# A change to a kernel

A Trainium2 kernel in Tile for eight cores. Each change is traced through the code before it is run; then its result is given, and at the end why.

## The inputs

From the reference program:

~~~python
kernel_name = 'mk_adaln_d1_jaxref_r8_d82fc0'
~~~

The reference program's inputs, by name, type and shape, before any split over the cores:

~~~text
L0_attn_x: bfloat16 [8, 1024, 128]
L0_attn_W1: bfloat16 [128, 128]
L0_attn_b1: bfloat16 [128]
L0_attn_W2: bfloat16 [128, 16]
L0_attn_b2: bfloat16 [16]
L0_attn_W3: bfloat16 [128, 16]
L0_attn_b3: bfloat16 [16]
L0_attn_Wl1: bfloat16 [128, 128]
L0_attn_bl1: bfloat16 [128]
L0_attn_Wl2: bfloat16 [128, 128]
L0_attn_bl2: bfloat16 [128]
L0_attn_Wf1: bfloat16 [256, 128]
L0_attn_bf1: bfloat16 [128]
L0_attn_Wf2: bfloat16 [128, 128]
L0_attn_bf2: bfloat16 [128]
L0_attn_state_init: bfloat16 [1, 128, 16]
L0_attn_A: bfloat16 [128, 16]
L0_ffn_W1: bfloat16 [8, 128, 512]
L0_ffn_b1: bfloat16 [8, 512]
L0_ffn_W2: bfloat16 [8, 512, 128]
L0_ffn_b2: bfloat16 [8, 128]
L0_ffn_Wr: bfloat16 [128, 8]
L0_ffn_br: bfloat16 [8]
L0_c: bfloat16 [8, 128]
L0_wmod: bfloat16 [128, 768]
~~~

## The kernel

This version passes the check below.

~~~python
from concourse import bass, mybir
BF = mybir.dt.bfloat16
F16 = mybir.dt.float16
F32 = mybir.dt.float32
I32 = mybir.dt.int32
ACT = mybir.ActivationFunctionType
ALU = mybir.AluOpType
AX = mybir.AxisListType
ET = mybir.EngineType
NJ = 4
T = NJ * 128
TH = T // 2
POOL_PAIRS = ((0, 1, 2, 3, 4, 5, 6), (0, 1, 2, 3, 4, 5, 6, 7))
OUTS = {q: (q - 3,) for q in range(3, 19)}
OUTS[9], OUTS[10] = (6, 7), ()
NB = 11
def input_shard_spec():
    m = ("core_a", "core_b", "hbm")
    return {"L0_attn_x": (m, None, None), "L0_c": (m, None)}
def run(gen):
    while True:
        try:
            next(gen)
        except StopIteration as e:
            return e.value
def weave(main, fill, ratio, skip=0):
    res = [None, None]
    alive = [True, True]
    def step(k, g):
        if alive[k]:
            try:
                next(g)
            except StopIteration as e:
                res[k], alive[k] = e.value, False
    n, acc = 0, 0.0
    while alive[0]:
        step(0, main)
        n += 1
        if n > skip:
            acc += ratio
            while acc >= 1:
                step(1, fill)
                acc -= 1
    while alive[1]:
        step(1, fill)
    return res
def kernel(tc, ins, outs):
    nc = tc.nc
    out = outs[0]
    V, S, G, PE = nc.vector, nc.scalar, nc.gpsimd, nc.tensor
    P = lambda k: ins["L0_attn_" + k]
    F = lambda k: ins["L0_ffn_" + k]
    from contextlib import ExitStack
    with ExitStack() as st:
        cp = st.enter_context(tc.sbuf_pool(name="const", bufs=1))
        wp = st.enter_context(tc.sbuf_pool(name="work", bufs=2))
        pp = st.enter_context(tc.psum_pool(name="ps", bufs=1))
        st.enter_context(tc.manual_schedule(engines={ET.PE, ET.Activation, ET.DVE, ET.Pool, ET.SP}))
        def mm_tile(dt=F32, name="mm"):
            return pp.tile([128, 512], dt, name=name, tag="mm", bufs=3)
        def load(name, ap, shape, eng, dt=BF):
            t = cp.tile(shape, dt, name="w_" + name)
            eng.dma_start(out=t[:], in_=ap)
            return t
        colh = cp.tile([128, 6], BF, name="colh")
        nc.scalar.dma_start(out=colh[:, 0:1], in_=ins["L0_c"][:, :].rearrange("o k -> k o"))
        S.preload_act_table_set("natural_log_exp_and_others")
        xt_ = cp.tile([128, 8, 128], BF, name="x_in")
        xv = P("x")[0, :, :].rearrange("(p j) d -> p j d", j=8)
        nc.sync.dma_start(out=xt_[:, 0:4, :], in_=xv[:, 0:4, :])
        wmod = load("wmod", ins["L0_wmod"][:, :], [128, 768], nc.sync)
        Wl1 = load("Wl1", P("Wl1")[:, :], [128, 128], nc.sync)
        W1a = load("W1a", P("W1")[:, :], [128, 128], nc.sync)
        Wf2 = load("Wf2", P("Wf2")[:, :], [128, 128], nc.sync)
        Wl2 = load("Wl2", P("Wl2")[:, :], [128, 128], nc.sync)
        Wf1 = load("Wf1", P("Wf1")[:, :].rearrange("(a k) h -> k a h", a=2), [128, 2, 128], nc.sync)
        nc.sync.dma_start(out=xt_[:, 4:8, :], in_=xv[:, 4:8, :])
        io_f = cp.tile([128, 128], F32, name="io_f")
        G.iota(io_f[:], [[1, 128]], base=0, channel_multiplier=-1, allow_small_or_imprecise_dtypes=True)
        for i, k in ((1, "bl1"), (2, "bl2"), (3, "bf1"), (5, "b1")):
            nc.gpsimd.dma_start(out=colh[:, i:i + 1], in_=P(k)[:].unsqueeze(1))
        A = load("A", P("A")[:, :], [128, 16], nc.gpsimd)
        nc.gpsimd.dma_start(out=colh[:, 4:5], in_=P("bf2")[:].unsqueeze(1))
        Ar = load("Ar", P("A")[:, :].rearrange("(c e) n -> c (e n)", e=8), [16, 128], nc.gpsimd)
        h0r = load("h0", P("state_init")[0, :, :].rearrange("(c e) n -> c (e n)", e=8), [16, 128], nc.gpsimd)
        W3a = load("W3a", P("W3")[:, :], [128, 16], nc.gpsimd)
        W2a = load("W2a", P("W2")[:, :], [128, 16], nc.gpsimd)
        rows = cp.tile([2, 128], BF, name="rows")
        for i, k in enumerate(("b2", "b3")):
            nc.sync.dma_start(
                out=rows[i:i + 1, :].rearrange("o (a n) -> o a n", a=8),
                in_=P(k)[:].unsqueeze(0).unsqueeze(0).to_broadcast([1, 8, 16]))
        Wr = load("Wr", F("Wr")[:, :], [128, 8], nc.sync)
        br = load("br", F("br")[:].unsqueeze(0).to_broadcast([128, 8]), [128, 8], nc.sync)
        b1p = cp.tile([128, 512], BF, name="b1p")
        b2p = cp.tile([128, 128], BF, name="b2p")
        warm = cp.tile([128, 512], F16, name="warm")
        V.memset(warm[:], 0.0)
        eps = cp.tile([128, 1], F32, name="eps")
        V.memset(eps[:], 1e-5)
        identb = cp.tile([128, 128], BF, name="identb")
        V.tensor_scalar(identb[:], io_f[:], 0.0, None, op0=ALU.is_equal)
        ident = cp.tile([128, 128], F16, name="ident")
        V.tensor_scalar(ident[:], io_f[:], 0.0, None, op0=ALU.is_equal)
        eighth = cp.tile([128, 128], F16, name="eighth")
        V.memset(eighth[:], 0.125)
        wps = pp.tile([128, 512], F32, name="wps", tag="po", bufs=1)
        def heat(n):
            for _ in range(n):
                PE.matmul(wps[:], lhsT=warm[:, 0:128], rhs=warm[:], start=True, stop=True)
        io_j = cp.tile([128, 8], F32, name="io_j")
        G.iota(io_j[:], [[-16, 8]], base=0, channel_multiplier=1, allow_small_or_imprecise_dtypes=True)
        rev8 = cp.tile([128, 8], F32, name="rev8")
        G.iota(rev8[:], [[-1, 8]], base=8, channel_multiplier=0, allow_small_or_imprecise_dtypes=True)
        rev_p = cp.tile([128, 1], F32, name="rev_p")
        G.iota(rev_p[:], [[0, 1]], base=8, channel_multiplier=-1, allow_small_or_imprecise_dtypes=True)
        ones = cp.tile([128, 128], F16, name="ones")
        upper = cp.tile([128, 128], F16, name="upper")
        Lc = cp.tile([8, 2, 8], F16, name="Lc")
        io512 = cp.tile([128, T], F16, name="io512")
        slotid = cp.tile([128, NB], F32, name="slotid")
        iob = cp.tile([8, 3], F32, name="iob")
        iob128 = cp.tile([8, 3], F32, name="iob128")
        ioe = cp.tile([8, 8], F32, name="ioe")
        pidx = cp.tile([8, 1], F32, name="pidx")
        h2s = [cp.tile([128, T + 128], F16, name=f"h2s{i}") for i in range(2)]
        W1t = cp.tile([128, 8, 512], F16, name="W1t")
        fold = cp.tile([128, 128], F16, name="fold")
        sel = cp.tile([128, 8, 128], F16, name="sel")
        last = cp.tile([128, 1], F32, name="last")
        def consts_sort():
            def iota(ap, pat, base, cm):
                G.iota(ap, pat, base=base, channel_multiplier=cm, allow_small_or_imprecise_dtypes=True)
            lf = cp.tile([8, 2, 8], F32, name="lf")
            iota(lf[:], [[1, 2], [1, 8]], 0, -1)
            iota(io512[:], [[1, T]], 0, 0)
            iota(slotid[:], [[128, NB]], -1024, 1)
            iota(iob[:], [[1, 3]], 0, 0)
            iota(iob128[:], [[128, 3]], 128, 0)
            iota(ioe[:], [[1, 8]], 0, 0)
            iota(pidx[:], [[0, 1]], 0, 1)
            G.memset(ones[:], 1.0)
            for t in h2s:
                G.memset(t[:, T:T + 128], 0.0)
            io_p = cp.tile([128, 1], F32, name="io_p")
            iota(io_p[:], [[0, 1]], 0, 1)
            G.memset(sel[:], 0.0)
            G.tensor_copy(sel[:, :, 127:128], identb[:, 0:8].unsqueeze(2))
            V.tensor_scalar(last[:], io_p[:], 127.0, None, op0=ALU.is_equal)
            V.tensor_scalar(fold[:], ident[:], last[:], cb1, op0=ALU.subtract, op1=ALU.mult)
            V.tensor_copy(fold[:, 127:128], sb)
            V.tensor_scalar(Lc[:], lf[:], 0.0, None, op0=ALU.is_gt)
            V.tensor_scalar(upper[:], io_f[:], 0.0, None, op0=ALU.is_gt)
        def ln_stats(src, tag):
            bs = wp.tile([128, NJ, 6], F32, name="bs" + tag, tag="bs")
            mv = wp.tile([128, NJ, 2], F32, name="mv" + tag, tag="mv")
            for j in range(NJ):
                V.bn_stats(bs[:, j, :], src[:, j, :])
            for j in range(NJ):
                V.bn_aggr(mv[:, j, :], bs[:, j, :])
            return mv
        def ln_rstd(mv, tag):
            r = wp.tile([128, NJ], F32, name="r" + tag, tag="ln_r")
            lv = wp.tile([128, NJ], F32, name="lv" + tag, tag="lv")
            S.activation(lv[:], mv[:, :, 1], ACT.Ln, bias=eps[:])
            S.activation(r[:], lv[:], ACT.Exp, scale=-0.5)
            return r
        def ln_rstd_v(mv, tag):
            v = wp.tile([128, NJ], F32, name="v" + tag, tag="ln_v")
            V.tensor_scalar(v[:], mv[:, :, 1], 1e-5, None, op0=ALU.add)
            yi = wp.tile([128, NJ], I32, name="yi" + tag, tag="ln_yi")
            V.tensor_scalar(yi[:], v[:].bitcast(I32), 1, None, op0=ALU.logical_shift_right)
            V.tensor_scalar(yi[:], yi[:], -1.0, float(0x5F3759DF), op0=ALU.mult, op1=ALU.add)
            y = yi[:].bitcast(F32)
            t = wp.tile([128, NJ], F32, name="t" + tag, tag="ln_t")
            u = wp.tile([128, NJ], F32, name="u" + tag, tag="ln_u")
            r = wp.tile([128, NJ], F32, name="r" + tag, tag="ln_r")
            for src, dst, a, c in ((y, u, 1.0, -3.0), (u[:], r, 1 / 16, -0.75)):
                V.scalar_tensor_tensor(t[:], src, a, v[:], op0=ALU.mult, op1=ALU.mult)
                V.tensor_tensor(t[:], t[:], src, op=ALU.mult)
                V.scalar_tensor_tensor(dst[:], t[:], c, src, op0=ALU.add, op1=ALU.mult)
            return r
        def ln_apply(src, dst, mv, r, j):
            V.tensor_scalar(dst[:, j, :], src[:, j, :], mv[:, j, 0:1], r[:, j:j + 1],
                            op0=ALU.subtract, op1=ALU.mult)
        HV = [slice(0, TH), slice(TH, T)]
        class Ps:
            def __init__(self, split, dt=F32):
                self.t = [mm_tile(dt)]
                if split:
                    self.t.append(pp.tile([128, T], dt, name="z2", tag="z", bufs=4))
                self.parts = HV if split else [slice(0, T)]
            def items(self):
                return [(k, t[:, 0:h.stop - h.start], h) for k, (t, h) in enumerate(zip(self.t, self.parts))]
        def evac(dst, ps, bias, relu):
            for k, t, h in ps.items():
                if k == 1:
                    S.activation(dst[:, h], t, ACT.Relu if relu else ACT.Identity, bias=bias)
                elif relu:
                    V.tensor_scalar(dst[:, h], t, bias, 0.0, op0=ALU.add, op1=ALU.max)
                else:
                    V.tensor_scalar(dst[:, h], t, bias, None, op0=ALU.add)
        def mm(ps, lhsT, rhs, start=True, stop=True):
            for k, t, h in ps.items():
                PE.matmul(t, lhsT=lhsT, rhs=rhs[:, h], start=start, stop=stop)
        heat(9)
        xi0 = xt_[:, 0:NJ, :]
        col = cp.tile([128, 8], F32, name="col")
        V.tensor_copy(col[:, 0:1], colh[:, 0:1])
        cc, bl1, bl2, bf1, bf2, b1r = [col[:, i:i + 1] for i in range(6)]
        ce = cp.tile([128, 1], F32, name="ce")
        V.tensor_scalar(ce[:], cc, -1.0, 80.0, op0=ALU.mult, op1=ALU.min)
        S.activation(ce[:], ce[:], ACT.Exp)
        mvA = ln_stats(xi0, "a0")
        rA = ln_rstd(mvA, "a0")
        S.preload_act_table_set("exp_and_others")
        V.tensor_scalar(ce[:], ce[:], 1.0, None, op0=ALU.add)
        V.reciprocal(ce[:], ce[:])
        silu = cp.tile([128, 128], F16, name="silu")
        V.tensor_tensor(silu[:], ce[:].to_broadcast([128, 128]), cc.to_broadcast([128, 128]), op=ALU.mult)
        mps = mm_tile(F32, "mps")
        for k, m in enumerate((0, 1, 3, 4)):
            PE.matmul(mps[:, k:k + 1], lhsT=wmod[:, m * 128:(m + 1) * 128], rhs=silu[:, 0:1], start=True, stop=True,
                      skip_group_check=True)
        gps = mm_tile(F32, "gps")
        PE.matmul(gps[:, 0:128], lhsT=silu[:], rhs=wmod[:, 256:384], start=True, stop=True, skip_group_check=True)
        PE.matmul(gps[:, 128:256], lhsT=silu[:], rhs=wmod[:, 640:768], start=True, stop=True, skip_group_check=True)
        xnA = wp.tile([128, NJ, 128], F16, name="xnA", tag="xn")
        for j in range(NJ):
            ln_apply(xi0, xnA, mvA, rA, j)
        tpA = Ps(True, F16)
        for j in range(NJ):
            PE.transpose(tpA.t[j // 2][:, (j % 2) * 128:(j % 2) * 128 + 128], xnA[:, j, :], ident[:])
        modc = cp.tile([128, 2, 2], F32, name="modc")
        V.tensor_copy(modc[:, :, 0], mps[:, 0:4:2])
        V.tensor_scalar(modc[:, :, 1], mps[:, 1:4:2], 1.0, None, op0=ALU.add)
        sa, ca1, sb, cb1 = modc[:, 0, 0:1], modc[:, 0, 1:2], modc[:, 1, 0:1], modc[:, 1, 1:2]
        wT = mm_tile(BF, "wT")
        PE.transpose(wT[:, 0:128], Wf2[:], identb[:])
        Wf2T = cp.tile([128, 128], BF, name="Wf2T")
        W21 = cp.tile([128, 128], F16, name="W21")
        gs0 = cp.tile([128, 256], F32, name="gs0")
        b1c = cp.tile([128, 1], F32, name="b1c")
        gg = cp.tile([128, 256], F32, name="gg")
        ga_bc, gb_bc = gg[:, 0:128], gg[:, 128:256]
        diag_ga = cp.tile([128, 128], F16, name="diag_ga")
        H = cp.tile([128, 2, 16, 8], F16, name="H")
        sgn = cp.tile([128, 2, 16], F32, name="sgn")
        Zn = cp.tile([128, 128, 16], BF, name="Zn")
        Znf = Zn[:].rearrange("k j n -> k (j n)")
        W2rep = cp.tile([128, 128], BF, name="W2rep")
        W3rep = cp.tile([128, 128], BF, name="W3rep")
        na = cp.tile([128, 16], BF, name="na")
        def consts_z():
            a1 = cp.tile([128, 16], BF, name="a1")
            G.tensor_scalar(a1[:], A[:], 0.0, 2.0, op0=ALU.is_lt, op1=ALU.mult)
            G.tensor_scalar(a1[:], a1[:], -1.0, None, op0=ALU.add)
            G.tensor_tensor(na[:], a1[:], A[:], op=ALU.mult)
            for q in range(4):
                sl = slice(q * 32, q * 32 + 32)
                G.tensor_tensor(Zn[:, sl, :], identb[:, sl].unsqueeze(2).to_broadcast([128, 32, 16]),
                                na[:].unsqueeze(1).to_broadcast([128, 32, 16]), op=ALU.mult)
        def consts_w():
            G.tensor_copy(W3rep[:].rearrange("k (a n) -> k a n", a=8), W3a[:].unsqueeze(1).to_broadcast([128, 8, 16]))
            G.tensor_copy(W2rep[:].rearrange("k (a n) -> k a n", a=8), W2a[:].unsqueeze(1).to_broadcast([128, 8, 16]))
        rowc = cp.tile([128, 34], F32, name="rowc")
        b2c, b3c = rowc[:, 32:33], rowc[:, 33:34]
        def consts_p():
            cps = mm_tile(BF, "cps")
            PE.transpose(cps[:, 0:16], Ar[:], identb[0:16, 0:16])
            PE.transpose(cps[:, 16:32], h0r[:], identb[0:16, 0:16])
            PE.transpose(cps[:, 32:34], rows[:], identb[0:2, 0:2])
            S.activation(rowc[:], cps[:, 0:34], ACT.Copy)
        def consts_v():
            gsg = cp.tile([128, 256], F32, name="gsg")
            V.tensor_scalar(gsg[:], gs0[:], 0.0, 2.0, op0=ALU.is_ge, op1=ALU.mult)
            gab = cp.tile([128, 256], F32, name="gab")
            V.scalar_tensor_tensor(gab[:], gsg[:], -1.0, gs0[:], op0=ALU.add, op1=ALU.mult)
            V.tensor_scalar(gab[:], gab[:], 0.25, None, op0=ALU.max)
            V.scalar_tensor_tensor(gg[:], gsg[:], -1.0, gab[:], op0=ALU.add, op1=ALU.mult)
        def consts_g():
            G.tensor_scalar(sgn[:, 0, :], rowc[:, 0:16], 0.0, None, op0=ALU.is_ge)
            G.tensor_scalar(sgn[:, 1, :], rowc[:, 0:16], 0.0, None, op0=ALU.is_lt)
            mj0 = cp.tile([128, 8], F32, name="mj0")
            G.tensor_scalar(mj0[:], io_j[:], 0.0, None, op0=ALU.is_ge)
            maskj = cp.tile([128, 8], F32, name="maskj")
            G.tensor_scalar(maskj[:], io_j[:], 15.0, None, op0=ALU.is_le)
            G.tensor_tensor(maskj[:], maskj[:], mj0[:], op=ALU.mult)
            G.tensor_tensor(diag_ga[:], ident[:], ga_bc, op=ALU.mult)
            Hm = cp.tile([128, 16, 8], F32, name="Hm")
            G.tensor_tensor(Hm[:], rowc[:, 16:32].unsqueeze(2).to_broadcast([128, 16, 8]),
                            maskj[:].unsqueeze(1).to_broadcast([128, 16, 8]), op=ALU.mult)
            G.tensor_tensor(Hm[:], Hm[:], ga_bc.rearrange("p (c j) -> p c j", c=16), op=ALU.mult)
            G.tensor_tensor(H[:], Hm[:].unsqueeze(1).to_broadcast([128, 2, 16, 8]),
                            sgn[:].unsqueeze(3).to_broadcast([128, 2, 16, 8]), op=ALU.mult)
        def modulate(dst, tp, scale, bias):
            for k, t, h in tp.items():
                if k == 1:
                    S.activation(dst[:, h], t, ACT.Identity, bias=bias, scale=scale)
                else:
                    V.tensor_scalar(dst[:, h], t, scale, bias, op0=ALU.mult, op1=ALU.add)
        def front(i, box, tp, split, table, hooks=(), side=None):
            hT = wp.tile([128, T], F16, name="hT")
            modulate(hT, tp, ca1, sa)
            if split:
                V.tensor_copy(col[:, 1:6], colh[:, 1:6])
                S.activation(Wf2T[:], wT[:, 0:128], ACT.Copy)
                S.activation(gs0[:], gps[:, 0:256], ACT.Copy)
            yield
            ps = Ps(split)
            mm(ps, Wl1[:], hT)
            psf = Ps(split)
            mm(psf, Wf1[:, 0, :], hT, True, False)
            l1 = wp.tile([128, T], F16, name="l1")
            evac(l1, ps, bl1, True)
            yield
            ps = Ps(split)
            mm(ps, Wl2[:], l1)
            l2 = wp.tile([128, T], F16, name="l2")
            if table:
                for k, t, h in ps.items():
                    S.activation(l2[:, h], t, ACT.Tanh, bias=bl2)
                S.preload_act_table_set("natural_log_exp_and_others")
            else:
                yt = wp.tile([128, T], F32, name="yt")
                V.tensor_scalar(yt[:], ps.t[0][:], bl2, 40.0, op0=ALU.add, op1=ALU.min)
                yield
                next(side)
                yield
                S.activation(yt[:], yt[:], ACT.Exp, scale=2.0)
                S.activation(yt[:], yt[:], ACT.Ln, bias=1.0)
                yield
                S.activation(yt[:], yt[:], ACT.Exp, scale=-1.0)
                V.tensor_scalar(l2[:], yt[:], -2.0, 1.0, op0=ALU.mult, op1=ALU.add)
            for hook in hooks:
                hook()
            if split:
                w21 = mm_tile(F32, "w21")
                PE.matmul(w21[:, 0:128], lhsT=Wf2T[:], rhs=W1a[:], start=True, stop=True)
                b21 = mm_tile(F32, "b21")
                PE.matmul(b21[:, 0:1], lhsT=W1a[:], rhs=colh[:, 4:5], start=True, stop=True)
                V.tensor_copy(W21[:], w21[:, 0:128])
                V.tensor_tensor(b1c[:], b21[:, 0:1], b1r, op=ALU.add)
            yield
            mm(psf, Wf1[:, 1, :], l2, False, True)
            f1 = wp.tile([128, T], F16, name="f1")
            evac(f1, psf, bf1, True)
            yield
            ps = Ps(split)
            mm(ps, W21[:], f1)
            yc = wp.tile([128, T], F32, name="yc")
            ex = wp.tile([128, T], F32, name="ex")
            de = wp.tile([128, T], F16, name="de")
            for k, t, h in ps.items():
                V.tensor_scalar(yc[:, h], t, b1c[:], 30.0, op0=ALU.add, op1=ALU.min)
            if not split:
                yield
                next(side)
                yield
            for k, t, h in ps.items():
                S.activation(ex[:, h], yc[:, h], ACT.Exp)
            for k, t, h in ps.items():
                S.activation(yc[:, h], ex[:, h], ACT.Ln, bias=1.0)
            psx = mm_tile(F32, "psx")
            PE.matmul(psx[:], lhsT=Wf2[:], rhs=f1[:], start=True, stop=True)
            if not split:
                yield
            for k, t, h in ps.items():
                V.scalar_tensor_tensor(de[:, h], t, b1c[:], yc[:, h], op0=ALU.add, op1=ALU.max)
            xt = wp.tile([128, T], F16, name="xt")
            if split:
                S.activation(xt[:], psx[:], ACT.Identity, bias=bf2)
            else:
                V.tensor_scalar(xt[:], psx[:], bf2, None, op0=ALU.add)
            box["f"][i] = (de, xt)
            yield
        def front_c(i, box):
            de, xt = box["f"][i]
            psc = mm_tile(F32, "psc")
            PE.matmul(psc[:], lhsT=W3rep[:], rhs=xt[:], start=True, stop=True)
            Cr = box["C"][i] = wp.tile([128, T], F16, name="Cr")
            V.tensor_scalar(Cr[:], psc[:], b3c, None, op0=ALU.add)
        def front_q(i, box):
            de, xt = box["f"][i]
            psb = mm_tile(F32, "psb")
            PE.matmul(psb[:], lhsT=W2rep[:], rhs=xt[:], start=True, stop=True)
            CB = wp.tile([128, T], F16, name="CB")
            V.scalar_tensor_tensor(CB[:], psb[:], b2c, box["C"][i][:], op0=ALU.add, op1=ALU.mult)
            q = wp.tile([128, T], F16, name="q")
            V.tensor_tensor(q[:], xt[:], de[:], op=ALU.mult)
            yield
            pcb = mm_tile(F32, "pcb")
            PE.matmul(pcb[:], lhsT=eighth[:], rhs=CB[:], start=True, stop=True)
            qc = box["q"][i] = wp.tile([128, T], F16, name="qc")
            V.tensor_tensor(qc[:], pcb[:], q[:], op=ALU.mult)
            yield
        def attention(box):
            po, Es, gcs = {}, {}, {}
            def outs_(q):
                i, p = divmod(q, 8)
                if p == 0:
                    po[i] = pp.tile([128, NJ, 128], F32, name="po", tag="po", bufs=1)
                for k in range(2):
                    for s in range(2):
                        c = p * 2 + s
                        for j in range(NJ):
                            PE.matmul(po[i][:, j, c * 8:(c + 1) * 8], lhsT=gcs[q][k][:, s, j * 128:(j + 1) * 128],
                                      rhs=H[:, k, c, :], start=(c == 0 and j == 0 and k == 0), stop=False,
                                      skip_group_check=True)
                if p == 7:
                    for j in range(NJ):
                        PE.matmul(po[i][:, j, :], lhsT=box["q"][i][:, j * 128:(j + 1) * 128], rhs=diag_ga[:],
                                  start=False, stop=True, skip_group_check=True)
                    box["po"][i] = po[i]
            zs = {}
            def z_(q):
                i, p = divmod(q, 8)
                for s in range(2):
                    c = p * 2 + s
                    z = pp.tile([128, T], F32, name="z", tag="z", bufs=4)
                    PE.matmul(z[:], lhsT=Znf[:, c * 128:(c + 1) * 128], rhs=box["f"][i][0][:], start=True, stop=True)
                    zs[c + 16 * i] = z
            def weigh(q, k, src):
                i, p = divmod(q, 8)
                gc = wp.tile([128, 2, T], F16, name=f"gc{k}", bufs=5)
                eng = G if k == 0 and p in POOL_PAIRS[i] else V
                eng.tensor_tensor(gc[:], src[:], box["C"][i][:].unsqueeze(1).to_broadcast([128, 2, T]), op=ALU.mult)
                gcs.setdefault(q, {})[k] = gc
            z_(0)
            for q in range(16 + 3):
                if q == 15:
                    box["z"] = True
                if q + 1 < 16:
                    while box["f"][(q + 1) // 8] is None:
                        yield
                    z_(q + 1)
                if q < 16:
                    E = Es[q] = wp.tile([128, 2, T], F16, name="E", bufs=6)
                    for s in range(2):
                        S.activation(E[:, s, :], zs.pop(q * 2 + s)[:], ACT.Exp)
                yield
                if 1 <= q <= 16:
                    g = wp.tile([128, 2, T], F16, name="g", bufs=4)
                    S.activation(g[:], Es[q - 1][:], ACT.Exp, scale=-1.0, bias=1.0)
                    weigh(q - 1, 0, Es[q - 1])
                    weigh(q - 1, 1, g)
                for k in OUTS.get(q, ()):
                    outs_(k)
                yield
        def route(i, po):
            x2 = wp.tile([128, NJ, 128], F32, name="x2")
            V.tensor_tensor(x2[:], po[:], xt_[:, i * NJ:(i + 1) * NJ, :], op=ALU.add)
            mv = ln_stats(x2, "b")
            yield
            if i == 0:
                yield
                yield
                r = ln_rstd(mv, "b")
                yield
            else:
                r = ln_rstd_v(mv, "b")
            xn = wp.tile([128, NJ, 128], F16, name="xn2")
            for j in range(NJ):
                ln_apply(x2, xn, mv, r, j)
            yield
            tp = Ps(False, F16)
            for j in range(NJ):
                PE.transpose(tp.t[0][:, j * 128:(j + 1) * 128], xn[:, j, :], ident[:])
            G.memset(xn[:, :, 127:128], 1.0)
            h2T = wp.tile([128, T], F16, name="h2T")
            modulate(h2T, tp, cb1, sb)
            yield
            lp = mm_tile(F32, "lp")
            for j in range(NJ):
                PE.matmul(lp[:, j * 8:(j + 1) * 8], lhsT=h2T[:, j * 128:(j + 1) * 128], rhs=Wr[:], start=True, stop=True,
                          skip_group_check=True)
            yield
            lg = wp.tile([128, NJ, 8], F32, name="lg")
            V.tensor_tensor(lg[:], lp[:, 0:NJ * 8].rearrange("p (j e) -> p j e", j=NJ),
                            br[:].unsqueeze(1).to_broadcast([128, NJ, 8]), op=ALU.add)
            mx = wp.tile([128, NJ], F32, name="mx")
            V.tensor_reduce(mx[:], lg[:], axis=AX.X, op=ALU.max)
            V.tensor_tensor(lg[:], lg[:], mx[:].unsqueeze(2).to_broadcast([128, NJ, 8]), op=ALU.subtract)
            w8 = wp.tile([128, NJ, 8], F32, name="w8")
            r8 = rev8[:].unsqueeze(1).to_broadcast([128, NJ, 8])
            V.scalar_tensor_tensor(w8[:], lg[:], 0.0, r8, op0=ALU.is_ge, op1=ALU.mult)
            lab = wp.tile([128, NJ], F32, name="lab")
            V.tensor_reduce(lab[:], w8[:], axis=AX.X, op=ALU.max)
            labx = lab[:].unsqueeze(2).to_broadcast([128, NJ, 8])
            oh = wp.tile([128, NJ, 8], F16, name="oh")
            V.tensor_tensor(oh[:], w8[:], labx, op=ALU.is_equal)
            ol = wp.tile([128, NJ, 8], F16, name="ol")
            V.tensor_tensor(ol[:], labx, r8, op=ALU.is_gt)
            yield
            if i == 0:
                yield
            cn = mm_tile(F32, "cn")
            pl = cn[:, 0:64].rearrange("p (a j e) -> p a j e", a=2, j=NJ)
            def count(o, w, x):
                PE.matmul(o, lhsT=w, rhs=x, start=False, stop=False, skip_group_check=True)
            for a in range(2):
                PE.matmul(pl[:, a], lhsT=upper[:], rhs=oh[:], start=(a == 0), stop=False, skip_group_check=True)
            for k in range(1, NJ):
                for a in range(2):
                    count(pl[:, a, k:NJ, :], ones[:], oh[:, 0:NJ - k, :])
            for k in range(NJ):
                count(pl[:, 0], ones[:], ol[:, k, :].unsqueeze(1).to_broadcast([128, NJ, 8]))
            for k in range(NJ):
                count(cn[0:8, 64:65], oh[:, k, :], ones[:, 0:1])
            yield
            pr = wp.tile([128, 2, NJ, 8], F32, name="pr")
            V.tensor_tensor(pr[:], pl, oh[:].unsqueeze(1).to_broadcast([128, 2, NJ, 8]), op=ALU.mult)
            pos = wp.tile([128, 2, NJ], F32, name="pos")
            V.tensor_reduce(pos[:], pr[:], axis=AX.X, op=ALU.add)
            base = wp.tile([1, 8], I32, name="base")
            V.tensor_copy(base[:], cn[0:1, 0:8])
            perm = wp.tile([128, NJ, T], F16, name="perm")
            for j in range(NJ):
                V.tensor_scalar(perm[:, j, :], io512[:], pos[:, 0, j:j + 1], None, op0=ALU.is_equal)
            t3 = wp.tile([8, 3], F32, name="t3")
            V.tensor_tensor(t3[:], cn[0:8, 64:65].to_broadcast([8, 3]), iob128[:], op=ALU.is_gt)
            t1 = wp.tile([8, 1], F32, name="t1")
            V.tensor_reduce(t1[:], t3[:], axis=AX.X, op=ALU.add)
            t1h = wp.tile([8, 1], F16, name="t1h")
            V.tensor_copy(t1h[:], t1[:])
            yield
            if i == 0:
                yield
                yield
            xs = mm_tile(F32, "xs")
            for j in range(NJ):
                PE.matmul(xs[:], lhsT=xn[:, j, :], rhs=perm[:, j, :], start=(j == 0), stop=(j == NJ - 1))
            if i == 0:
                yield
                yield
                V.tensor_copy(h2s[i][:, 0:T], xs[:])
            else:
                V.tensor_copy(h2s[i][:, 0:TH], xs[:, 0:TH])
                S.activation(h2s[i][:, TH:T], xs[:, TH:T], ACT.Copy)
            PE.matmul(cn[:, 72:88], lhsT=t1h[:].to_broadcast([8, 128]), rhs=Lc[:], start=False, stop=True,
                      skip_group_check=True)
            ov = wp.tile([128, 2, 8], F32, name="ov")
            V.tensor_copy(ov[:], cn[:, 72:88].rearrange("p (a e) -> p a e", a=2))
            yield
            return dict(i=i, x2=x2, lg=lg, base=base, oh=oh, ov=ov, lab=lab, pos=pos)
        def places(rt):
            oh, ov, lab, pos = rt["oh"], rt["ov"], rt["lab"], rt["pos"]
            def total(x):
                for h in (4, 2, 1):
                    G.tensor_tensor(x[:, :, 0:h], x[:, :, 0:h], x[:, :, h:2 * h], op=ALU.add)
                return x[:, :, 0]
            c3 = wp.tile([8, 3, 8], F32, name="c3")
            for b in range(3):
                G.tensor_scalar(c3[:, b, :], ov[0:8, 1, :], float(b), None, op0=ALU.is_le)
            eb = total(c3)
            ebi = rt["ebi"] = wp.tile([1, 3], I32, name="ebi")
            G.tensor_scalar(ebi[:], eb[0:1, :], 7.0, None, op0=ALU.min)
            o3 = wp.tile([1, 3, 8], F32, name="o3")
            for b in range(3):
                G.tensor_scalar(o3[:, b, :], ioe[0:1, :], eb[0:1, b:b + 1], None, op0=ALU.is_equal)
            g8 = wp.tile([1, 8], F32, name="g8")
            G.tensor_scalar(g8[:], ov[0:1, 0, :], -128.0, None, op0=ALU.mult)
            bf = wp.tile([1, 8], F32, name="bf")
            G.tensor_copy(bf[:], rt["base"][:])
            G.tensor_tensor(g8[:], g8[:], bf[:], op=ALU.add)
            G.tensor_tensor(o3[:], o3[:], g8[:].unsqueeze(1).to_broadcast([1, 3, 8]), op=ALU.mult)
            sti = rt["sti"] = wp.tile([1, 3], I32, name="sti")
            stf = wp.tile([1, 3], F32, name="stf")
            G.tensor_tensor(stf[:], total(o3), iob128[0:1, :], op=ALU.add)
            G.tensor_scalar(sti[:], stf[:], float(T), None, op0=ALU.min)
            ohb = rt["ohb"] = wp.tile([128, 3], F16, name="ohb")
            G.memset(ohb[:], 0.0)
            G.tensor_scalar(ohb[0:8, :], eb, pidx[:], None, op0=ALU.is_equal)
            po_ = wp.tile([128, NJ, 8], F32, name="po_")
            G.tensor_tensor(po_[:], oh[:], ov[:, 0, :].unsqueeze(1).to_broadcast([128, NJ, 8]), op=ALU.mult)
            ovx = wp.tile([128, NJ], F32, name="ovx")
            G.tensor_tensor(ovx[:], total(po_), lab[:], op=ALU.add)
            G.tensor_scalar(ovx[:], ovx[:], -1.0, None, op0=ALU.add)
            isov = wp.tile([128, NJ], F32, name="isov")
            G.tensor_scalar(isov[:], pos[:, 1, :], 128.0, None, op0=ALU.is_ge)
            G.tensor_tensor(ovx[:], ovx[:], isov[:], op=ALU.mult)
            G.tensor_tensor(ovx[:], ovx[:], lab[:], op=ALU.subtract)
            G.tensor_scalar(ovx[:], ovx[:], 128.0, None, op0=ALU.mult)
            slot = wp.tile([128, NJ], F16, name="slot")
            G.tensor_tensor(slot[:], ovx[:], pos[:, 1, :], op=ALU.add)
            yield
            bp = mm_tile(F32, "bp")
            for j in range(NJ):
                PE.matmul(bp[:, j * 128:(j + 1) * 128], lhsT=slot[:, j:j + 1].to_broadcast([128, 128]), rhs=ident[:],
                          start=True, stop=True, skip_group_check=True)
            prow = wp.tile([128, T], F16, name="prow")
            S.activation(prow[:], bp[:], ACT.Copy)
            yield
            permT = rt["permT"] = wp.tile([128, NB, T], F16, name="permT")
            for b in range(NB):
                V.tensor_scalar(permT[:, b, :], prow[:], slotid[:, b:b + 1], None, op0=ALU.is_equal)
                if b % 2 == 1:
                    yield
            yield
        def gate_of(lg, by_tanh):
            u = wp.tile([128, NJ, 8], F32, name="u")
            if by_tanh:
                S.activation(u[:], lg[:], ACT.Tanh, scale=0.5)
                d = wp.tile([128, NJ, 8], F32, name="ud")
                V.tensor_scalar(d[:], u[:], -1.0, 1.0, op0=ALU.mult, op1=ALU.add)
                V.reciprocal(d[:], d[:])
                V.scalar_tensor_tensor(u[:], u[:], 1.0, d[:], op0=ALU.add, op1=ALU.mult)
            else:
                S.activation(u[:], lg[:], ACT.Exp)
            gate = wp.tile([128, NJ], F32, name="gate")
            V.tensor_reduce(gate[:], u[:], axis=AX.X, op=ALU.add)
            V.reciprocal(gate[:], gate[:])
            return gate
        def fold_weights():
            for e in range(8):
                wp_ = mm_tile(F32, "wf")
                PE.matmul(wp_[:], lhsT=fold[:], rhs=W1s[:, e, :], start=True, stop=False)
                PE.matmul(wp_[:], lhsT=sel[:, e, :], rhs=b1p[:], start=False, stop=True)
                V.tensor_copy(W1t[:, e, :], wp_[:])
                yield
        def get(t, hi, why):
            return list(nc.values_load_multi_w_load_instructions(t, engines=(ET.PE,), min_val=0, max_val=hi,
                                                                 skip_runtime_bounds_check_because=why)[1])
        def hot(rt, b):
            o = identb[:, b:b + 1] if b < 8 else rt["ohb"][:, b - 8:b - 7]
            return o.to_broadcast([128, 128])
        def weights(W, rt, b, cols):
            if b < 8:
                return W[:, b, cols]
            return W[:, bass.ds(rt["expert3"][b - 8], 1), cols].rearrange("k o f -> k (o f)")
        def l1_block(rt, b, ps):
            if b == 0:
                rt["first"] = get(rt["base"][:], T, "a count of the piece's tokens")
            if b == 8:
                rt["first"] += get(rt["sti"][:], T, "a place in the piece, or 128 to 384 for an empty block")
                rt["expert3"] = get(rt["ebi"][:], 7, "clamped to 7, a sum of comparisons")
            x = h2s[rt["i"]][:, bass.ds(rt["first"][b], 128)]
            for f in range(4):
                o = ps[:, f * 128:(f + 1) * 128]
                PE.matmul(o, lhsT=weights(W1t, rt, b, slice(f, 512, 4)), rhs=x, start=True, stop=True, skip_group_check=True)
        def gelu_block(rt, b, ps):
            hid = wp.tile([128, 512], F16, name="hid", bufs=6)
            S.activation(hid[:], ps[:], ACT.Gelu)
            rt.setdefault("hid", {})[b] = hid
        def l2_block(rt, b):
            if b % 4 == 0:
                rt["y"] = mm_tile(F32, "y")
            o = rt["y"][:, (b % 4) * 128:(b % 4) * 128 + 128]
            for f in range(4):
                PE.matmul(o, lhsT=rt["hid"][b][:, f * 128:(f + 1) * 128],
                          rhs=weights(W2s, rt, b, slice(f * 128, (f + 1) * 128)), start=(f == 0), stop=False,
                          skip_group_check=True)
            PE.matmul(o, lhsT=hot(rt, b), rhs=b2p[:], start=False, stop=True, skip_group_check=True)
            if b % 4 == 3 or b == NB - 1:
                n = (b % 4 + 1) * 128
                ys = wp.tile([128, 512], F16, name="ys", bufs=4)
                if rt["i"] == 0:
                    S.activation(ys[:, 0:n], rt["y"][:, 0:n], ACT.Copy)
                else:
                    V.tensor_copy(ys[:, 0:n], rt["y"][:, 0:n])
                rt.setdefault("ys", []).append(ys)
        def blocks(rt, pre):
            for b in range(NB + 2):
                if b < NB:
                    if b >= len(pre):
                        ps = pp.tile([128, T], F32, name="z", tag="z", bufs=4)
                        l1_block(rt, b, ps)
                        gelu_block(rt, b, ps)
                if b >= 2:
                    l2_block(rt, b - 2)
                yield
        def unsort(rt, gate, ob, eng, tag):
            gg_ = wp.tile([128, NJ, 128], F32, name="gg_")
            G.tensor_tensor(gg_[:], gb_bc.unsqueeze(1).to_broadcast([128, NJ, 128]),
                            gate[:].unsqueeze(2).to_broadcast([128, NJ, 128]), op=ALU.mult)
            if tag == "po":
                rps = [pp.tile([128, 2, 128], F32, name="rp", tag="po", bufs=1)]
            else:
                rps = [mm_tile(F32, "rp")[:, 0:256].rearrange("p (j d) -> p j d", j=2)]
            rps.append(pp.tile([128, T], F32, name="rp2", tag="z", bufs=4)[:, 0:256].rearrange("p (j d) -> p j d", j=2))
            for g in range(3):
                while len(rt.get("ys", ())) <= g:
                    yield
                for j in range(NJ):
                    for b in range(4 * g, min(4 * g + 4, NB)):
                        PE.matmul(rps[j // 2][:, j % 2, :], lhsT=rt["permT"][:, b, j * 128:(j + 1) * 128],
                                  rhs=rt["ys"][g][:, (b % 4) * 128:(b % 4) * 128 + 128], start=(b == 0 and j % 2 == 0),
                                  stop=(b == NB - 1), skip_group_check=True)
                    if g == 2 and j % 2:
                        o1 = wp.tile([128, 2, 128], F32, name="o1")
                        V.tensor_tensor(o1[:], rps[j // 2][:], gg_[:, j - 1:j + 1, :], op=ALU.mult)
                        eng.tensor_tensor(ob[j // 2], o1[:], rt["x2"][:, j - 1:j + 1, :], op=ALU.add)
                        rt["done"] = True
                    yield
        PARTS = ((0, NJ), (NJ, 2), (NJ + 2, 2))
        every = [cp.tile([128, 8, n * 128], BF, name=f"every{j0}") for j0, n in PARTS]
        def send(k, ob):
            inc = cc_.remote_dma_broadcast_einops(every[k][:], ob[:].rearrange("p j d -> p (j d)"), remote_sem=cc_.sems[k],
                                                  repeat="R p f -> S p R f")
            cc_.wait_inc(cc_.sems[k], inc, acquire=[every[k][:]])
        def store(k):
            j0, n = PARTS[k]
            for h in range(2):
                rs = slice(4 * h, 4 * h + 4)
                (nc.sync, nc.scalar if k == 2 else nc.sync)[h].dma_start(
                    out=out[rs, :, :].rearrange("r (p j) d -> p r (j d)", j=8)[:, :, j0 * 128:(j0 + n) * 128],
                    in_=every[k][:, rs, :])
        consts_z()
        consts_w()
        G.memset(b1p[:], 0.0)
        G.memset(b2p[:], 0.0)
        W1s = load("W1s", F("W1")[:, :, :].rearrange("e k f -> k e f"), [128, 8, 512], nc.sync)
        W2s = load("W2s", F("W2")[:, :, :].rearrange("e (k c) d -> k e (c d)", c=4), [128, 8, 512], nc.sync)
        nc.sync.dma_start(out=b1p[0:8, :], in_=F("b1")[:, :])
        nc.sync.dma_start(out=b2p[0:8, :], in_=F("b2")[:, :])
        box = {"z": False, "f": [None, None], "C": [None, None], "q": [None, None], "po": [None, None]}
        xiB = xt_[:, NJ:2 * NJ, :]
        xnB = wp.tile([128, NJ, 128], F16, name="xnB", tag="xn")
        mvB = []
        fa = front(0, box, tpA, True, True, (lambda: mvB.append(ln_stats(xiB, "a1")),))
        for k in range(4):
            next(fa)
            heat(1)
            if k == 2:
                consts_p()
        run(fa)
        rB = ln_rstd(mvB[0], "a1")
        def ln_b():
            for j in range(NJ):
                ln_apply(xiB, xnB, mvB[0], rB, j)
        ln_b()
        consts_v()
        consts_sort()
        consts_g()
        def fill():
            tp = Ps(False, F16)
            for j in range(NJ):
                PE.transpose(tp.t[0][:, j * 128:(j + 1) * 128], xnB[:, j, :], ident[:])
            front_c(0, box)
            yield
            yield from front(1, box, tp, False, False, (), front_q(0, box))
            front_c(1, box)
            yield
            yield from front_q(1, box)
            yield from fold_weights()
            while box["po"][0] is None:
                yield
            rt = yield from route(0, box["po"][0])
            box["gate"] = gate_of(rt["lg"], False)
            while box["po"][1] is None:
                yield
            pre = []
            for b in range(3):
                pre.append(mm_tile(F32, "l1p"))
                l1_block(rt, b, pre[b])
            return rt, pre
        _, (rtA, preA) = weave(attention(box), fill(), 1)
        cc_ = st.enter_context(tc.collective(replica_groups=[list(range(8))], shared_outs=[e[:] for e in every], sems=3))
        S.preload_act_table_set("gelu_and_others")
        S_r = route(1, box["po"][1])
        next(S_r)
        next(S_r)
        for b in range(3):
            gelu_block(rtA, b, preA[b])
        obA = wp.tile([128, NJ, 128], BF, name="ob")
        fA = blocks(rtA, preA)
        pA = places(rtA)
        for what in "pffffffffrfrrffrfpfrrpppppp":
            next({"f": fA, "r": S_r, "p": pA}[what], None)
        run(fA)
        run(pA)
        rtB = run(S_r)
        uA = unsort(rtA, box["gate"], [obA[:, 0:2, :], obA[:, 2:4, :]], G, "po")
        pB = places(rtB)
        gateB = gate_of(rtB["lg"], True)
        obB = [wp.tile([128, n, 128], BF, name=f"obB{k}") for k, (_, n) in enumerate(PARTS[1:])]
        g2 = unsort(rtB, gateB, [obB[0][:], obB[1][:]], V, "mm")
        fB = blocks(rtB, ())
        for k in range(NB + 2):
            next(fB)
            for _ in range((1, 0, 0, 0, 0, 1, 2, 2, 2)[k] if k < 9 else 0):
                next(pB, None)
            if k < 6:
                next(uA, None)
                next(uA, None)
            if k == 6:
                run(uA)
                send(0, obA)
            if k >= 8:
                next(g2)
                next(g2)
        store(0)
        while "done" not in rtB:
            next(g2)
        send(1, obB[0])
        store(1)
        run(g2)
        send(2, obB[1])
        store(2)
~~~

## The check

Each version is built for the chip and then run in the instruction-level simulator with its race detector on. The run must end, and the outputs must be finite and agree with the reference within bounds. A version can fail by a data race, a semaphore race, a deadlock, NaN or inf, wrong values, a read of memory that it has not written, or a refusal by the build. The simulator fills memory that was never written with NaN and refuses most reads of bytes that still belong to an earlier tile. Tile gives a tile its slot at its first write; tiles of one tag take their slots in the order in which the code first writes them, while other ready work may be reordered; a deadlock over slots is found when the kernel is built. The race detector takes semaphore waits and drains, with what follows from them, as order. Queue order serves between TensorE's matmuls and transposes, except in the row-tile case below; on another engine it does not order a compute instruction's write after an earlier compute instruction's read, whatever the distance. It also counts as data races, when nothing orders them, two engines on one PSUM bank and 32-partition quadrant, reads included; two matmuls from different row tiles of one tiling mode into one bank and quadrant; and two Pool instructions in which different Q7 cores both read or both write the same 16 partitions, the cores being counted from each operand's start partition. A wait on an engine's compute instruction covers its earlier compute instructions. Most reads of SBUF or PSUM bytes last written under another tensor's name are refused, padding included.

## Change 1, to the kernel above

~~~diff
--- before.py
+++ after.py
@@ -426,6 +426,7 @@
                 eng = G if k == 0 and p in POOL_PAIRS[i] else V
                 eng.tensor_tensor(gc[:], src[:], box["C"][i][:].unsqueeze(1).to_broadcast([128, 2, T]), op=ALU.mult)
                 gcs.setdefault(q, {})[k] = gc
+            fold = fold_weights()
             z_(0)
             for q in range(16 + 3):
                 if q == 15:
@@ -446,6 +447,8 @@
                     weigh(q - 1, 1, g)
                 for k in OUTS.get(q, ()):
                     outs_(k)
+                if q >= 1:
+                    next(fold, None)
                 yield
         def route(i, po):
             x2 = wp.tile([128, NJ, 128], F32, name="x2")
@@ -527,7 +530,7 @@
             if i == 0:
                 yield
                 yield
-            xs = mm_tile(F32, "xs")
+            xs = pp.tile([128, T], F32, name="xs", tag="z", bufs=4) if i else mm_tile(F32, "xs")
             for j in range(NJ):
                 PE.matmul(xs[:], lhsT=xn[:, j, :], rhs=perm[:, j, :], start=(j == 0), stop=(j == NJ - 1))
             if i == 0:
@@ -571,20 +574,31 @@
             ohb = rt["ohb"] = wp.tile([128, 3], F16, name="ohb")
             G.memset(ohb[:], 0.0)
             G.tensor_scalar(ohb[0:8, :], eb, pidx[:], None, op0=ALU.is_equal)
+            yield
             po_ = wp.tile([128, NJ, 8], F32, name="po_")
-            G.tensor_tensor(po_[:], oh[:], ov[:, 0, :].unsqueeze(1).to_broadcast([128, NJ, 8]), op=ALU.mult)
             ovx = wp.tile([128, NJ], F32, name="ovx")
-            G.tensor_tensor(ovx[:], total(po_), lab[:], op=ALU.add)
-            G.tensor_scalar(ovx[:], ovx[:], -1.0, None, op0=ALU.add)
             isov = wp.tile([128, NJ], F32, name="isov")
-            G.tensor_scalar(isov[:], pos[:, 1, :], 128.0, None, op0=ALU.is_ge)
-            G.tensor_tensor(ovx[:], ovx[:], isov[:], op=ALU.mult)
-            G.tensor_tensor(ovx[:], ovx[:], lab[:], op=ALU.subtract)
-            G.tensor_scalar(ovx[:], ovx[:], 128.0, None, op0=ALU.mult)
             slot = wp.tile([128, NJ], F16, name="slot")
-            G.tensor_tensor(slot[:], ovx[:], pos[:, 1, :], op=ALU.add)
-            yield
-            bp = mm_tile(F32, "bp")
+            ovb = ov[:, 0, :].unsqueeze(1).to_broadcast([128, NJ, 8])
+            if rt["i"] == 0:
+                G.tensor_tensor(po_[:], oh[:], ovb, op=ALU.mult)
+                G.tensor_tensor(ovx[:], total(po_), lab[:], op=ALU.add)
+                G.tensor_scalar(ovx[:], ovx[:], -1.0, None, op0=ALU.add)
+                G.tensor_scalar(isov[:], pos[:, 1, :], 128.0, None, op0=ALU.is_ge)
+                G.tensor_tensor(ovx[:], ovx[:], isov[:], op=ALU.mult)
+                G.tensor_tensor(ovx[:], ovx[:], lab[:], op=ALU.subtract)
+                G.tensor_scalar(ovx[:], ovx[:], 128.0, None, op0=ALU.mult)
+                G.tensor_tensor(slot[:], ovx[:], pos[:, 1, :], op=ALU.add)
+            else:
+                V.tensor_tensor(po_[:], oh[:], ovb, op=ALU.mult)
+                V.tensor_reduce(ovx[:], po_[:], axis=AX.X, op=ALU.add)
+                V.tensor_tensor(ovx[:], ovx[:], lab[:], op=ALU.add)
+                V.tensor_scalar(isov[:], pos[:, 1, :], 128.0, None, op0=ALU.is_ge)
+                V.scalar_tensor_tensor(ovx[:], ovx[:], -1.0, isov[:], op0=ALU.add, op1=ALU.mult)
+                V.tensor_tensor(ovx[:], ovx[:], lab[:], op=ALU.subtract)
+                V.scalar_tensor_tensor(slot[:], ovx[:], 128.0, pos[:, 1, :], op0=ALU.mult, op1=ALU.add)
+            yield
+            bp = pp.tile([128, T], F32, name="bp", tag="z", bufs=4)
             for j in range(NJ):
                 PE.matmul(bp[:, j * 128:(j + 1) * 128], lhsT=slot[:, j:j + 1].to_broadcast([128, 128]), rhs=ident[:],
                           start=True, stop=True, skip_group_check=True)
@@ -669,10 +683,12 @@
                 if b >= 2:
                     l2_block(rt, b - 2)
                 yield
-        def unsort(rt, gate, ob, eng, tag):
-            gg_ = wp.tile([128, NJ, 128], F32, name="gg_")
-            G.tensor_tensor(gg_[:], gb_bc.unsqueeze(1).to_broadcast([128, NJ, 128]),
+        def gains(gate):
+            t = wp.tile([128, NJ, 128], F32, name="gg_")
+            G.tensor_tensor(t[:], gb_bc.unsqueeze(1).to_broadcast([128, NJ, 128]),
                             gate[:].unsqueeze(2).to_broadcast([128, NJ, 128]), op=ALU.mult)
+            return t
+        def unsort(rt, gg_, ob, eng, tag):
             if tag == "po":
                 rps = [pp.tile([128, 2, 128], F32, name="rp", tag="po", bufs=1)]
             else:
@@ -742,7 +758,6 @@
             front_c(1, box)
             yield
             yield from front_q(1, box)
-            yield from fold_weights()
             while box["po"][0] is None:
                 yield
             rt = yield from route(0, box["po"][0])
@@ -764,21 +779,24 @@
             gelu_block(rtA, b, preA[b])
         obA = wp.tile([128, NJ, 128], BF, name="ob")
         fA = blocks(rtA, preA)
+        ggA = gains(box["gate"])
         pA = places(rtA)
-        for what in "pffffffffrfrrffrfpfrrpppppp":
+        for what in "pffffffffrfrrffrpfpfrrpppppp":
             next({"f": fA, "r": S_r, "p": pA}[what], None)
         run(fA)
         run(pA)
         rtB = run(S_r)
-        uA = unsort(rtA, box["gate"], [obA[:, 0:2, :], obA[:, 2:4, :]], G, "po")
+        uA = unsort(rtA, ggA, [obA[:, 0:2, :], obA[:, 2:4, :]], G, "po")
         pB = places(rtB)
-        gateB = gate_of(rtB["lg"], True)
+        next(pB)
+        next(pB)
+        ggB = gains(gate_of(rtB["lg"], True))
         obB = [wp.tile([128, n, 128], BF, name=f"obB{k}") for k, (_, n) in enumerate(PARTS[1:])]
-        g2 = unsort(rtB, gateB, [obB[0][:], obB[1][:]], V, "mm")
+        g2 = unsort(rtB, ggB, [obB[0][:], obB[1][:]], V, "mm")
         fB = blocks(rtB, ())
         for k in range(NB + 2):
             next(fB)
-            for _ in range((1, 0, 0, 0, 0, 1, 2, 2, 2)[k] if k < 9 else 0):
+            for _ in range((0, 0, 1, 1, 1, 1, 1, 1)[k] if k < 8 else 0):
                 next(pB, None)
             if k < 6:
                 next(uA, None)
@@ -786,7 +804,7 @@
             if k == 6:
                 run(uA)
                 send(0, obA)
-            if k >= 8:
+            if k >= 7:
                 next(g2)
                 next(g2)
         store(0)
~~~

### Trace

1. Hunks in order.
   - `attention` makes `fold = fold_weights()` and calls `next(fold, None)` for q >= 1. This touches tag `mm` (3 slots), `W1t`, PE and V.
   - `route` puts `xs` in tag `z` (4 slots) when i is 1.
   - `places` gains a `yield` after `ohb`. The slot arithmetic stays on G for i = 0 and goes to V for i = 1. `bp` moves from `mm` to `z`.
   - `unsort` takes a ready `gg_`, now made by the new `gains`.
   - `fill` loses `yield from fold_weights()`.
   - The driver string gains one `p`. `pB` is advanced twice before `fB`, then by the tuple `(0, 0, 1, 1, 1, 1, 1, 1)` for k < 8. `g2` starts at k = 7 instead of 8.

2. Does the local name `fold` hide the tile that `fold_weights` reads? The assignment is local to `attention`. `fold_weights` is defined in `kernel`, so its `lhsT=fold[:]` is the kernel's tile. That tile is written by `V.tensor_scalar(fold[:], ident[:], ...)` and `V.tensor_copy(fold[:, 127:128], sb)` in `consts_sort`, which runs before `weave`. `sel`, `W1s` and `b1p` are also written before it. No shadowing fault.

3. Does the generator finish? It yields once per expert, so q = 1 runs e = 0, q = 4 runs e = 3 and q = 8 runs e = 7. At q = 9 the default None absorbs the end. `W1t` is first read by `l1_block` in `fill` after `box["po"][1]`, set at q = 18. All eight slices exist by then.

4. Can `wf` be a fourth live `mm` tile? Each `wf` is written and evacuated by `V.tensor_copy(W1t[:, e, :], wp_[:])` before the yield, so it adds one. In `front(1, ...)`, `psf` alone is live from the `l1` step to `f1`. Later `ps` is live, and at the yield after `PE.matmul(psx[:], ...)` both `ps` and `psx` are live. Two plus `wf` is three, which fits `bufs=3`. In `route(0)`, `cn` and `xs` are two, and fold has ended by then.

5. Does the earlier `route(0)` hurt tag `po`? `outs_(7)` runs at q = 9, attention step 20, and `fill` (front_q ended at step 15) enters `route` in the same round. `x2` is therefore read from `po[0]` before `outs_(8)` at q = 11 writes `po[1]`. That is an easier order for the single slot.

6. Tag `z` after the weave: each `blocks` tile is written and read by Gelu in one step. `xs` for i = 1 is evacuated without a yield between, and `bp` is copied to `prow` at once. `rp2` stays live for A until k = 6 and for B from its first write at k = 7. At most three are live at once, within four.

7. Are the new V operands legal? `oh`, `ov`, `po_`, `lab`, `isov` and `pos` are SBUF tiles from partition 0, so both inputs start in one quadrant, as the Trainium skill's VectorE page advises. `V.tensor_reduce(ovx[:], po_[:], ...)` reduces the free axis, which the engine supports. The arithmetic is (ovx + lab - 1) * isov - lab, then times 128 plus pos, the same as on G.

8. `gains` for A reads `box["gate"]`, set in `fill`, and `gb_bc`, set by `consts_v`. `gains` for B reads the tile returned by `gate_of(rtB["lg"], True)`. With two `gg_` tiles and `bufs=2`, both fit.

9. How many calls does `places` now need? Call 1 ends after `ohb`. Call 2 ends after `slot`. Call 3 writes `bp` and `prow`. The loop `for b in range(NB)` with NB = 11 yields where `b % 2 == 1`: call 4 writes b = 0, 1; call 5 writes 2, 3; call 6 writes 4, 5; call 7 writes 6, 7; call 8 writes 8, 9. Call 9 writes b = 10 and reaches the last yield. Nine calls are needed, where the earlier version needed eight.

10. Piece A: the string "pffffffffrfrrffrpfpfrrpppppp" has 1 + 1 + 1 + 6 = 9 `p`, and `run(pA)` drains the rest. It has 13 `f`, equal to NB + 2, and 6 `r`, which with the two earlier `next(S_r)` make the eight yields of `route(1)`. `sti` and `ebi` are still written in call 1, before `l1_block` at b = 8. A is whole.

11. Piece B: the two `next(pB)` lines are calls 1 and 2. The tuple then gives k = 0: 0, k = 1: 0, k = 2: call 3, k = 3: call 4, k = 4: call 5, k = 5: call 6, k = 6: call 7, k = 7: call 8. From k = 8, `if k < 8 else 0` gives none. The total is eight. The former tuple gave 1 + 1 + 2 + 2 + 2 = 8, which matched the former eight calls; the added `yield` raised the need and the total did not follow.

12. Does anything drain `pB` later? After the loop come `store(0)`, `next(g2)`, `send(1, obB[0])`, `store(1)`, `run(g2)`, `send(2, obB[1])` and `store(2)`. No `run(pB)` appears. So `V.tensor_scalar(permT[:, 10, :], ...)` is never emitted for B.

13. Is slice 10 read? In `unsort` with g = 2 the range is `range(8, min(12, 11))`, so b = 8, 9, 10, with `lhsT=rt["permT"][:, b, j * 128:(j + 1) * 128]`. `ys` number 3 appears when `l2_block` runs b = 10 at k = 12, and `g2` then reads `permT[:, 10, 0:128]` for j = 0, with the other j following. Columns 10 * 512 to 11 * 512 of B's tile have no writer.

14. Could the bytes hold an earlier tile? `permT` is a `wp` tag with two slots. A's tile is read until `run(uA)` at k = 6, while B's is first written at k = 3, so B takes the other slot, which nothing wrote before. Slice 10 is untouched memory, and the simulator fills that with NaN. Both token halves of B would accumulate it through PE.

15. Slices read earlier are in time: `g2` at k = 7 and 8 reads b = 0 to 3 (written k = 3, 4), and at k = 9 and 10 reads 4 to 7 (written k = 5, 6).

16. Weighing: the fold move, the `z` moves and the V arithmetic close. The missing ninth call on `pB` is certain on every schedule. The PE read of `permT[:, 10, :]` for piece B is a read of memory never written; the NaN in the output would be its consequence. The forecast is failure by an unwritten read, with NaN as the alternative label.

Verdict before the run: it reads memory that it has not written, or goes out of bounds (chance of passing: 3 in 100).

### Result

The version read memory that it had not written, or went out of bounds.

~~~text
concourse.bass_interp.WorkerFailure: Worker process crashed during simulation: 1 (exit code 1), 2 (exit code 1), 3 (exit code 1), 4 (exit code 1), 5 (exit code 1), 6 (exit code 1), 7 (exit code 1), 8 (exit code 1)
Worker 1 raised RuntimeError: Attempt to read data for sbuf tensor permT_1545 (id: 277) accessed memory that's uninitialized
(The other workers' errors are in this exception's `raised`, and on stderr.)
~~~

## Trying a fix

Steps 9, 11, 12 and 13 of the trace hold: Worker 1's `permT_1545` is likely piece B's `permT`, whose slice 10 needs the ninth `next(pB, None)`; the changed tuple leaves only eight calls. The repair supplies it at k = 8, ahead of the slice-10 reads at k = 12; piece A already has nine.

~~~diff
--- before.py
+++ after.py
@@ -797,5 +797,5 @@
         for k in range(NB + 2):
             next(fB)
-            for _ in range((0, 0, 1, 1, 1, 1, 1, 1)[k] if k < 8 else 0):
+            for _ in range((0, 0, 1, 1, 1, 1, 1, 1, 1)[k] if k < 9 else 0):
                 next(pB, None)
             if k < 6:
~~~

Two calls before the loop and seven inside make nine, so `V.tensor_scalar(permT[:, 10, :], ...)` is issued at k = 8, four rounds before `g2` reads slice 10. The call takes no PSUM slot and no new tile. The remaining risk is a fault that the unwritten read hid, in the moved `fold_weights`, the `z` tiles or the final sends; the slot counts of the PSUM tags close on paper, so a pass is likely. Chance of passing: 90 in 100.

The patched version passed the check.

The patched version was not run on a chip. The run confirms that piece B lacked its ninth call and that making it at k = 8 is enough; it cures the fault. It gives up no part of the change. The pass covers the hunks together and proves none of them alone. `run(pB)` after the `k` loop would come too late, since `g2` reads slice 10 at k = 12.

## Why change 1 failed

The rule is that bytes must be written before they are read; it comes from the check, whose simulator fills unwritten memory with NaN and refused the read. Before the change, the eight calls that the old tuple made on `pB` matched its eight yields, so the last slice was written although nothing drained the generator. A chip would be harmed (not run): the matmuls would multiply block 10's results by leftover SBUF bytes, so piece B's outputs could not be trusted.

The trace in hindsight. Steps 9, 11, 12 and 13 decided it, and the passing run bears them out. The failing result settles the choice left in step 16: the unwritten read is met before any NaN output.

Two steps carry false timings, neither changing the outcome. Step 6, "live for A until k = 6": `uA` has 3 × 4 = 12 yields and k = 0 to 5 gives 12 calls, so A's last read is at k = 5. Its "for B from its first write at k = 7" is k = 8, since k = 7 runs j = 0 and 1, which use `rps[0]`. Step 14, "read until `run(uA)` at k = 6", is likewise k = 5.

No step rests on left-out lines.

To carry over. When a `yield` is added to a generator that a driver advances a fixed number of times, recount the calls for every instance, and check whether a drain such as `run(pA)` exists for each of them.
